# A change to a kernel

A Trainium2 kernel in raw Bass. Each change is traced through the code before it is run; then its result is given, and at the end why.

## The inputs

From the reference program:

~~~python
kernel_name = 'mk_metaformer_d2_conv_nhwc512_r4_d45907'
~~~

The reference program's inputs, by name, type and shape:

~~~text
x: float32 [8, 24, 24, 128]
L0_conv_wq_w: float32 [16, 128]
L0_conv_wq_b: float32 [16]
L0_conv_wk_w: float32 [16, 128]
L0_conv_wk_b: float32 [16]
L0_conv_wv_w: float32 [16, 128]
L0_conv_wv_b: float32 [16]
L0_conv_out_w: float32 [128, 16]
L0_conv_out_b: float32 [128]
L0_conv_w_bias_table: float32 [24, 24]
L0_ffn_router: float32 [128, 8]
L0_ffn_shared_gate: float32 [128, 64]
L0_ffn_shared_up: float32 [128, 64]
L0_ffn_shared_down: float32 [64, 128]
L0_ffn_W_gate: float32 [8, 128, 64]
L0_ffn_W_up: float32 [8, 128, 64]
L0_ffn_W_down: float32 [8, 64, 128]
L1_conv_Wq: float32 [128, 16]
L1_conv_Wk: float32 [128, 16]
L1_conv_Wv: float32 [128, 128]
L1_conv_gamma: float32 [1]
L1_ffn_switch_w: float32 [16, 128]
L1_ffn_switch_b: float32 [16]
L1_ffn_expert_w: float32 [16, 128, 128]
L1_ffn_expert_b: float32 [16, 128]
~~~

## The kernel

This version passes the check below. Parts that the changes do not touch are left out, as marked.

~~~python
from contextlib import ExitStack
import concourse.bass as bass
from concourse import mybir
F32 = mybir.dt.float32
F32R = mybir.dt.float32r
BF16 = mybir.dt.bfloat16
I32 = mybir.dt.int32
ALU = mybir.AluOpType
ACT = mybir.ActivationFunctionType
AX = mybir.AxisListType
B, S, C = 8, 24, 128
SS = S * S
N = B * SS
P = 128
NT = N // P
HID = 16
G96 = 4 * S
T96 = SS // G96
E2, H2 = 8, 64
NB2 = E2 // 2 + 1
# ... lines 21 to 24 left out
GT = 9
CH = 3 * P
HALF = SS // 2
NB_SS = -(-SS // P)
EPS_C, EPS_T = 1e-6, 1e-5
K_ID, K_TRI, K_ONE, K_DIAG, K_SEL, K_SGN, K_PRI, K_EB = 0, 128, 256, 384, 480, 992, 994, 1026
K_N = K_EB + 16
K_COLS = K_N + NT
class Steps:
    def __init__(self, eng, sem):
        self.eng, self.sem, self.base, self.n = eng, sem, 0, 0
    def did(self, ins):
        ins.then_inc(self.sem, 1)
        self.n += 1
    def wait(self):
        self.eng.wait_ge(self.sem, self.base + self.n)
# ... lines 41 to 46 left out
def metaformer_kernel(nc, A, out):
    ctx = ExitStack()
    with ctx:
        def sb(name, shape, dt=F32):
            return ctx.enter_context(nc.sbuf_tensor(name, shape, dt))
# ... lines 52 to 61 left out
        R = sb("R", [P, NT, C])
        konst = sb("konst", [P, K_COLS])
        ident = konst[:, K_ID:K_ID + P]
        xn = [sb(f"xn{p}", [P, GT, C]) for p in range(2)]
        NG = NT // GT
        st_all = sb("st", [P, NG, GT, 6])
        sm_all = sb("sm", [P, NG, 6, GT])
        rstd_all = sb("rstd", [P, NG, GT])
        st, sm, rstd = ([a[:, g] for g in range(NG)] for a in (st_all, sm_all, rstd_all))
        xTf = [sb(f"xTf{p}", [P, CH]) for p in range(2)]
# ... lines 72 to 78 stand in the diff
        slots = nc.dram_tensor("slots", [2 * SLOTS + N, C], F32, kind="Internal").ap()
        combine_w = nc.dram_tensor("combine_w", [E2, N], F32, kind="Internal").ap()
        def norm_stats(d, src, n, p, rows, eps, var_ok, mean=0.5):
            for t in range(n):
                ins = nc.vector.bn_stats(st[p][:rows, t, :], src[:, t, :])
            norm_moments(d, ins, n, p, rows, eps, var_ok, mean)
        def norm_moments(d, ins, n, p, rows, eps, var_ok, mean=0.5):
            moments(d, ins, st[p][:rows, 0:n, :], sm[p], n, rows, eps, var_ok, mean)
        def moments(d, ins, s, m, n, rows, eps, var_ok, mean):
            d.did(ins)
# ... lines 89 to 99 left out
            nc.vector.tensor_scalar(m[:rows, 5, :n], m[:rows, 3, :n], 1.0 / C, eps,
                                    ALU.mult, ALU.add).then_inc(var_ok, 1)
        NORM_STEPS = 7
        def norm_rstd(n, p, rows, rstd_ok):
            nc.gpsimd.tensor_tensor(rstd[p][:rows, :n], sm[p][:rows, 5, :n], neg_half[:rows, :n],
                                    ALU.pow).then_inc(rstd_ok, 1)
        def norm_apply(src, n, p, rows, xn_ok):
            for t in range(n):
                ins = nc.vector.tensor_scalar(xn[p][:rows, t, :], src[:, t, :], sm[p][:rows, 4, t:t + 1],
                                              rstd[p][:rows, t:t + 1], ALU.subtract, ALU.mult)
# ... lines 110 to 116 stand in the diff
        wstage = sb("wstage", [C, wcol + 2 * C])
        gu_w = [sb(f"gu_w{h}", [C, wcol + 2 * C], F32R) for h in range(2)]
        wd = sb("wd", [P, NB2, C])
# ... lines 120 to 122 left out
        gam = sb("gam", [P, 1])
        ew = sb("ew", [C, E1, C])
        eb = sb("eb", [P, E1, C])
# ... lines 126 to 132 stand in the diff
        local = ExitStack()
        ctx.callback(local.close)
        def lsb(name, shape, dt=F32):
            return local.enter_context(nc.sbuf_tensor(name, shape, dt))
        kvq = lsb("kvq", [G96, B, T96, 3 * HID])
        stage1 = ExitStack()
        ctx.callback(stage1.close)
        xall = stage1.enter_context(nc.sbuf_tensor("xall", [G96, B * T96, C], F32))
        NB1 = B * T96
        st1 = stage1.enter_context(nc.sbuf_tensor("st1", [G96, NB1, 6], F32))
# ... lines 143 to 157 left out
        ldt, ldk, ldo, ldr, lds = (sem(n) for n in "ldt ldk ldo ldr lds".split())
        with nc.Block() as block:
            @block.sync
            def _(sp):
                for b in range(B):
                    sp.dma_start(xall[:, T96 * b:T96 * (b + 1), :],
                                 A["x"][b].rearrange("(t r) w c -> (r w) t c", r=4)).then_inc(xa_in[b], 16)
                    if b == 0:
                        sp.dma_start(ident, A["konst"][:, K_ID:K_ID + P]).then_inc(ldi, 16)
                        sp.dma_start(wkvq[:], A["wkvq"]).then_inc(ldw, 16)
                    if b == 2:
                        sp.dma_start(bkvq[:], A["bkvq"].to_broadcast([G96, T96 * 3 * HID])).then_inc(ldb, 16)
                for k in range(4):
                    sp.dma_start(tabT[k * S:(k + 1) * S, :], A["tabT"]).then_inc(ldt, 16)
                sp.dma_start(konst[:, K_ID + P:], A["konst"][:, K_ID + P:]).then_inc(ldk, 16)
                sp.wait_ge(wo0, 1)
                sp.dma_start(wo[0:HID, :], A["woT"]).then_inc(ldo, 16)
                sp.dma_start(wo[32:33, :], A["ob"].rearrange("(o c) -> o c", o=1)).then_inc(ldo, 16)
                sp.dma_start(R[:], A["x"].rearrange("b h w c -> (b h w) c").rearrange(
                    "(t p) c -> p t c", p=P)).then_inc(ldr, 16)
                sp.dma_start(wstage[:], A["wstage"]).then_inc(lds, 16)
            @block.gpsimd
            def _(pool):
                nc.gpsimd.memset(wo[:], 0.0).then_inc(wo0, 1)
                nc.gpsimd.memset(neg_half[:], -0.5).then_inc(msk, 1)
                nc.gpsimd.memset(half1[:], -0.5).then_inc(msk, 1)
                nc.gpsimd.memset(ytok, 1.0).then_inc(msk, 1)
                pool.wait_ge(msk, 3)
                def add_bias(b):
                    pool.wait_ge(scl_ok, b + 1)
                    nc.gpsimd.tensor_tensor(kvq[:, b], scaled[b % 2][:].rearrange("p (t d) -> p t d", t=T96),
                                            bkvq[:].rearrange("p (t d) -> p t d", t=T96), ALU.add).then_inc(kvq_ok, 1)
# ... lines 190 to 201 left out
            def _(dve):
                d = Steps(dve, dve1)
                def variances(i):
                    for b in (2 * i, 2 * i + 1):
                        dve.wait_ge(xa_in[b], 16)
                        for t in range(T96 * b, T96 * (b + 1)):
                            ins = nc.vector.bn_stats(st1[:, t, :], xall[:, t, :])
# ... lines 209 to 221 left out
                def scale(b):
# ... lines 223 to 243 left out
            def _(pe):
# ... lines 245 to 268 left out
                nc.tensor.matmul(bank[7][:, :3 * HID], centre[:], wkvq[:], start=True, stop=True).then_inc(wc_ps, 1)
# ... lines 270 to 276 left out
            def _(act):
                def copy1(b):
# ... lines 279 to 281 left out
                    nc.scalar.activation(xaT[b % 2].rearrange("c (h n) -> c h n", h=2),
                                         psum[b % 2][:].rearrange("c (h n) -> c h n", h=2)[:, :, :HALF],
                                         ACT.Copy).then_inc(xaT_ok, 1)
                copy1(0)
                act.wait_ge(wc_ps, 1)
                nc.scalar.activation(wc[:], bank[7][:, :3 * HID], ACT.Copy).then_inc(wc_ok, 1)
# ... lines 288 to 298 left out
        mix_ps, qTs, y_ok, tok_ps, tok_ok = (sem(n) for n in "mix_ps qTs y_ok tok_ps tok_ok".split())
        y_in = sems("y_in")
        dve2 = sem("dve2")
        kv4 = kvq[:].rearrange("p b t (x d) -> p b t x d", x=3)
        split_h = sem("split_h")
        def btd(a):
# ... lines 305 to 310 stand in the diff
            @block.vector
            def _(dve):
# ... lines 313 to 315 left out
                for h in range(2):
                    nc.vector.tensor_tensor(half(ek, h), kv4[:, 4 * h:4 * h + 4, :, 0, :],
                                            kx[:].unsqueeze(1).to_broadcast([G96, 4, T96, HID]),
                                            ALU.subtract).then_inc(ksub, 1)
# ... lines 320 to 323 left out
                nc.vector.tensor_tensor(Wmix[:].rearrange("p (k i) -> p k i", k=4),
                                        konst[:G96, K_DIAG:K_DIAG + G96].rearrange("p (k i) -> p k i", k=4),
                                        tabT[:].unsqueeze(1).to_broadcast([G96, 4, S]), ALU.mult).then_inc(wmix, 1)
                for h in range(2):
                    dve.wait_ge(eks, h + 1)
                    nc.vector.tensor_tensor(half(ekv, h), half(ek, h), kv4[:, 4 * h:4 * h + 4, :, 1, :],
                                            ALU.mult).then_inc(ekvs, 1)
                for h in range(2):
# ... lines 332 to 337 left out
                    nc.vector.tensor_tensor(y[h], bank[3 * h + 1][:TD, :CH], m[:, 0], ALU.mult).then_inc(y_ok, 1)
            @block.scalar
            def _(act):
                act.wait_ge(ldt, 64)
                nc.scalar.activation(tabT[:], tabT[:], ACT.Exp).then_inc(tab, 1)
                nc.scalar.activation(btd(eq), kv4[:, :, :, 2, :], ACT.Exp, scale=-1.0).then_inc(eqs, 1)
                for h in range(2):
                    act.wait_ge(ksub, h + 1)
                    nc.scalar.activation(ek[:, 4 * h:4 * h + 4], ek[:, 4 * h:4 * h + 4], ACT.Exp).then_inc(eks, 1)
# ... lines 347 to 374 stand in the diff
                pe.wait_ge(dve2, 2)
                for h in range(2):
                    pe.wait_ge(ekvs, h + 1)
                    for b in range(4):
                        at = slice(b * G96, (b + 1) * G96)
                        nc.tensor.matmul(bank[3 * h][:TD, at], ek[:, 4 * h + b], Wmix[:], start=True, stop=True)
# ... lines 381 to 386 stand in the diff
        V = [sb(f"V{p}", [P, NB_SS, C + 1]) for p in range(2)]
        Q = [sb(f"Q{p}", [97, NB_SS * P], F32R) for p in range(3)]
# ... lines 389 to 401 left out
        xTH, xTL = wide1, wide2
        lm3, lg3 = sem("lm3"), sem("lg3")
        tr3, xt3, xl3 = (sem(n) for n in "tr3 xt3 xl3".split())
        dve3b, ex3, spl3, cps3, cH3, sl3 = (
            sem(n) for n in "dve3b ex3 spl3 cps3 cH3 sl3".split())
        wz3 = late_sem("wz3")
        cs, cin, cin0 = late_sems("cs", 3), late_sems("cin"), late_sem("cin_first")
# ... lines 409 to 415 stand in the diff
        CHUNKS = N // CH
        d8, ex8 = ([a[:, h * TH:(h + 1) * TH] for h in range(2)] for a in (
# ... lines 418 to 423 left out
        def first_max(d, v, oh, tmp, m):
            pri = konst[:, K_PRI:K_PRI + E2].unsqueeze(1).to_broadcast([P, TH, E2])
# ... lines 426 to 433 left out
        def choose(d, h, part):
            lg = lg2[:, h * TH:(h + 1) * TH, :]
            if part == 0:
                d.did(nc.vector.tensor_reduce(col[0][:], lg, AX.X, ALU.max))
                d.wait()
                nc.vector.tensor_tensor(d8[h], lg, wide(col[0]), ALU.subtract).then_inc(sl3, 1)
            elif part == 1:
                first_max(d, lg, w8[0], w8[2], col[0])
            elif part == 2:
                d.eng.wait_ge(sl3, h + 1)
# ... lines 444 to 450 left out
        def weigh(d, h):
            d.eng.wait_ge(ex3, h + 1)
# ... lines 453 to 457 left out
            nc.vector.tensor_tensor(weights[:, h * TH:(h + 1) * TH], w8[1][:], wide(col[1]),
                                    ALU.mult).then_inc(spl3, 1)
        cB = [pt_tiles[0][:, 0:E2 // 2, 0:CH], pt_tiles[1][:, 0:E2 // 2, P:P + CH]]
        def spread(sp, c, first=0, done=None):
            at = slice(CH * c, CH * (c + 1))
            by_half = combine_w[:, at].rearrange("(k two) n -> two k n", two=2)
            end = E2 // 2 if done is None else first + 1
            for half in range(2):
                sp.dma_start(cB[c % 2][H2 * half:H2 * (half + 1), first:end],
                             by_half[half:half + 1, first:end].to_broadcast([H2, end - first, CH])
                             ).then_inc(cin[c % 2] if done is None else done, 16)
        WB = (2, 3, 2, 3, 2) + EARLY * (4,)
        def store_weights(sp, first, end, done):
            at = slice(W_TILES[first][0] * P, W_TILES[end - 1][1] * P)
            sp.wait_ge(cH3, end)
            sp.dma_start(combine_w[:, at], cT[:, at]).then_inc(done, 16)
        def front_xT(n):
            return xTf[n % 2][:] if n < FRONT else sH[n % 2][:, :CH].bitcast(F32)
        def turn_bank(n):
            return bank[4 + n % 2 if n < FRONT else 4]
        def tiles3(n):
            return range(3 * n, 3 * n + 3)
# ... lines 480 to 488 stand in the diff
            nc.gpsimd.memset(zrow, 0.0).then_inc(z4, 1)
            pool.wait_ge(z4, 1)
            nc.gpsimd.memset(h4[0][H2:P], 0.0).then_inc(wz3, 1)
            pool.wait_ge(wz3, 2)
            rstd3(pool, 0)
# ... lines 494 to 499 stand in the diff
                                    bank[OUT_AT[n]][:, :CH].rearrange("p (t c) -> p t c", c=C),
                                    ALU.add).then_inc(tok_ok, 1)
        def stats3(dve, f, n):
            dve.wait_ge(tok_ok, n + 1)
# ... lines 504 to 510 stand in the diff
            nc.vector.tensor_tensor(xTL[:, at], turn_bank(n)[:, :CH], xTH[:, at].bitcast(F32),
                                    ALU.subtract).then_inc(xl3, 1)
        def keep_logits(dve, g):
# ... lines 514 to 526 stand in the diff
            for n in range(FRONT):
                residual3(dve, n)
                if n:
# ... lines 530 to 540 stand in the diff
            d = Steps(dve, dve3b)
# ... lines 542 to 564 stand in the diff
            if n >= 2:
                act.wait_ge(lm3, n - 1)
            nc.scalar.activation(front_xT(n), turn_bank(n)[:, :CH], ACT.Copy)
            nc.scalar.activation(xTH[:, CH * n:CH * (n + 1)], turn_bank(n)[:, :CH], ACT.Copy).then_inc(xt3, 1)
        def exponent3(act, h, at):
            act.wait_ge(sl3, h + 1)
# ... lines 571 to 576 stand in the diff
            normalised3(act, 2)
            for n in range(1, FRONT):
                copies3(act, n)
            exponent3(act, 0, 0)
        def weights_transposed(b):
            first, end = W_TILES[b]
            for t in range(first, end):
                last = nc.tensor.transpose(bank[WB[b]][:E2, (t - first) * P:(t - first + 1) * P], weights[:, t, :], ident)
            last.then_inc(cps3, 1)
        def project_out(pe, n):
            for t in range(3):
                last = nc.tensor.matmul(bank[OUT_AT[n]][:, t * P:(t + 1) * P],
                                        ytok[:, (3 * n + t) * P:(3 * n + t + 1) * P], wo[:],
# ... lines 590 to 599 stand in the diff
                pe.wait_ge(xl3, n)
            elif n >= 2:
                pe.wait_ge(xl3, n - 1)
            for t in tiles3(n):
                last = nc.tensor.transpose(turn_bank(n)[:, (t - 3 * n) * P:(t - 3 * n + 1) * P], xn[n // 3 % 2][:, t % GT, :], ident)
            last.then_inc(tr3, 1)
        def logits3(pe, n):
            pe.wait_ge(xt3, n + 1)
            if n >= FRONT:
                pe.wait_ge(xl3, n + 1)
# ... lines 610 to 614 left out
        def front_tensor(pe):
            pe.wait_ge(ldo, 32)
            for n in range(FRONT):
                if n in (0, CHUNKS // 2):
                    pe.wait_ge(y_in[n // (CHUNKS // 2)], 16 * T96)
# ... lines 620 to 637 stand in the diff
        y4 = [xTf[p][:] for p in range(2)]
        g_ps, u_ps, s_ok, t_ok, h_ok, dn, yS, zt, R_ok = (
            late_sem(n) for n in "g_ps u_ps s_ok t_ok h_ok dn yS zt R_ok".split())
# ... lines 641 to 646 left out
        hT, lT = wide1, wide2
# ... lines 648 to 657 left out
        def pair_unit(v):
            return v // (NB2 - 1) * NB2 + v % (NB2 - 1) + 1
# ... lines 660 to 664 left out
        JB = [(k * P, min(P, SS - k * P)) for k in range(NB_SS)]
        def energy_halves(u):
            return [j for j, (at, _) in enumerate(FIRST_E) if at == u]
# ... lines 668 to 681 stand in the diff
            sp.dma_start(K[q][0:64, :SS].bitcast(F32), sQK[n % 2][64:128, :].bitcast(F32)).then_inc(qk_in[n % 2], 16)
        def moe_gpsimd(pool):
                z = Steps(pool, k0)
# ... lines 685 to 692 left out
                for u in range(UNITS):
# ... lines 694 to 703 left out
                    nc.gpsimd.tensor_tensor(t4[v % 2], cB[c % 2][:, of_expert(u), :], s4[u % 2], ALU.mult).then_inc(t_ok, 1)
                    if u in RSTD3_AT:
                        rstd3(pool, RSTD3_AT[u])
                    elif u in RSTD_AT:
                        g = RSTD_AT.index(u)
                        pool.wait_ge(var5, g + 1)
                        norm_rstd(GT, g, P, rs5)
                    elif v > 8 and z.n < len(firsts) and u - 1 not in RSTD_AT:
                        ap, value = firsts[z.n]
                        pool.wait_ge(t_ok, v + 1)
                        z.did(nc.gpsimd.memset(ap.bitcast(F32), value))
                        z.wait()
# ... lines 716 to 721 stand in the diff
                sp.dma_start(ew[:], A["ew"]).then_inc(ld3, 16)
                sp.dma_start(eb[:], A["eb"].rearrange("(o e) c -> o e c", o=1).to_broadcast([P, E1, C])).then_inc(ld3, 16)
                sp.dma_start(ebr[:], A["eb"]).then_inc(ld3, 16)
# ... lines 725 to 728 left out
                store_weights(sp, 0, 1, cs[0])
                sp.wait_ge(cs[0], 16)
                spread(sp, 0, 0, cin0)
                spread(sp, 0, 1)
                store_weights(sp, 1, EARLY, cs[1])
                sp.wait_ge(cs[1], 16)
                spread(sp, 1)
# ... lines 736 to 744 stand in the diff
                        n = c - CHUNKS + 3
                        sp.wait_ge(k0, QK_FILLS)
                        sp.wait_ge(sth, 2 * (n + 1))
# ... lines 748 to 751 left out
        def moe_tensor(pe):
# ... lines 753 to 756 left out
                def feed(u):
# ... lines 758 to 764 left out
                    if not shared(u):
# ... lines 766 to 768 left out
                        else:
                            pe.wait_ge(cH3, EARLY)
                        product3(bank[2 + v % 2][:, :CH], slice((2 * k + 1) * P, (2 * k + 2) * P), tokens).then_inc(u_ps, 1)
                def down(u):
                    c, k = divmod(u, NB2)
# ... lines 774 to 781 stand in the diff
                    pe.wait_ge(xn5, 1)
                    if c:
                        pe.wait_ge(t_lo, c)
                    else:
                        pe.wait_ge(cH3, len(W_TILES))
                    for t in range(3):
                        last = nc.tensor.transpose(bank[4][:, t * P:(t + 1) * P], xn[0][:, 3 * c + t, :], ident)
                    last.then_inc(t_ps, 1)
                def first_qk(n, h):
# ... lines 791 to 798 left out
                    nc.tensor.matmul(o, gu_w[1][:, w], hT[:, at], start=False, stop=True).then_inc(qkh, 1)
                def first_energy(j):
# ... lines 801 to 807 left out
                    if b == 7:
                        pe.wait_ge(R_ok, u // NB2 - 1)
# ... lines 810 to 816 left out
                def back(c):
# ... lines 818 to 820 left out
                    else:
                        pe.wait_ge(tok_ok, CHUNKS)
                    if c < CHUNKS - 1 and halves_in(7, NB2 * (c + 1) + LAG + 1):
                        pe.wait_ge(eh_mx, halves_in(7, NB2 * (c + 1) + LAG + 1))
# ... lines 825 to 829 left out
                pe.wait_ge(tok_ok, 4)
                for u in range(UNITS + LAG):
# ... lines 832 to 835 left out
                    c, k = divmod(u - LAG - 1, NB2)
                    if k == 0 and c >= 1:
                        back(c - 1)
                    if u == 0:
                        pe.wait_ge(spl3, 1)
                        for b in range(EARLY):
# ... lines 842 to 857 stand in the diff
                        pe.wait_ge(spl3, 2)
                        pe.wait_ge(xl3, CHUNKS)
                        if b > EARLY:
                            pe.wait_ge(cH3, b)
                        weights_transposed(b)
                    if u in FIRST_T:
                        first_transposes(FIRST_T.index(u))
                    if u in FIRST_QK:
                        first_qk(*divmod(FIRST_QK.index(u), 2))
# ... lines 867 to 871 left out
        def moe_scalar(act):
                def silu(u):
                    act.wait_ge(g_ps, u + 1)
                    if u >= 2:
                        if shared(u - 2):
                            act.wait_ge(h_ok, u - 1)
                        else:
                            act.wait_ge(t_ok, pair(u - 2) + 1)
                    r = rows(u)
                    nc.scalar.activation(s4[u % 2][:r], bank[u % 2][:r, :CH], ACT.Silu).then_inc(s_ok, 1)
                def channels(c):
                    act.wait_ge(dn, NB2 * (c + 1))
                    if c >= 2:
                        act.wait_ge(zt, c - 1)
                    nc.scalar.activation(y4[c % 2], bank[5 + c % 2][:, :CH], ACT.Copy).then_inc(yS, 1)
                weights_copy(act, 0)
                silu(0)
                for b in range(1, EARLY):
                    weights_copy(act, b)
# ... lines 891 to 904 stand in the diff
                        c = FIRST_T.index(u)
                        act.wait_ge(t_ps, c + 1)
                        act.wait_ge(g_ps, 3 * NB2)
                        nc.scalar.activation(hT[:, c * CH:(c + 1) * CH], bank[4][:, :CH], ACT.Copy).then_inc(t_hi, 1)
                    if u in FIRST_QK:
                        j = FIRST_QK.index(u)
                        act.wait_ge(qkh, j + 1)
                        nc.scalar.activation(sH[j // 2][:, j % 2 * HALF:(j % 2 + 1) * HALF], bank[4][:, :HALF], ACT.Copy,
                                             scale=konst[:, K_SGN:K_SGN + 1]).then_inc(shh, 1)
                    if u == UNITS + 1:
                        act.wait_ge(mT, 1)
                        nc.scalar.activation(K[0][64:65, :SS], psum[1][0:1, :SS], ACT.Copy).then_inc(mH, 1)
# ... lines 917 to 919 left out
        def moe_vector(dve, d3, f3):
                def hidden(u):
                    if u >= 3:
                        dve.wait_ge(dn, u - 2)
                    if shared(u):
                        dve.wait_ge(s_ok, u + 1)
                        nc.vector.tensor_tensor(h4[u % 3][:H2], bank[u % 2][H2:P, :CH], s4[u % 2][:H2], ALU.mult).then_inc(h_ok, 1)
                    else:
                        dve.wait_ge(u_ps, pair(u) + 1)
                        dve.wait_ge(t_ok, pair(u) + 1)
                        nc.vector.tensor_tensor(h4[u % 3], bank[2 + pair(u) % 2][:, :CH], t4[pair(u) % 2],
                                                ALU.mult).then_inc(h_ok, 1)
# ... lines 932 to 936 left out
                def stats(g, part):
                    if part == 0:
                        dve.wait_ge(R_ok, 3 * (g + 1))
                    for t in range(3 * part, 3 * part + 3):
                        ins = nc.vector.bn_stats(st[g][:, t, :], R[:, GT * g + t, :])
                    if part == 2:
                        norm_moments(f, ins, GT, g, P, EPS_C, var5)
                def normalised(g, part):
                    if part == 0:
                        dve.wait_ge(rs5, g + 1)
                    for t in range(3 * part, 3 * part + 3):
                        ins = nc.vector.tensor_scalar(xn[g][:, t, :], R[:, GT * g + t, :], sm[g][:, 4, t:t + 1],
                                                      rstd[g][:, t:t + 1], ALU.subtract, ALU.mult)
                    if part == 2:
                        ins.then_inc(xn5, 1)
                def first_low(c):
                    dve.wait_ge(t_hi, c + 1)
                    at = slice(c * CH, (c + 1) * CH)
                    nc.vector.tensor_tensor(lT[:, at], bank[4][:, :CH], hT[:, at].bitcast(F32), ALU.subtract).then_inc(t_lo, 1)
                def first_stack(n, h):
                    dve.wait_ge(shh, 2 * n + h + 1)
                    at = slice(h * HALF, (h + 1) * HALF)
                    nc.vector.scalar_tensor_tensor(sQK[n][:, at], bank[4][:, :HALF], konst[:, K_SGN + 1:K_SGN + 2],
                                                   sH[n][:, at].bitcast(F32), ALU.mult, ALU.subtract).then_inc(sth, 1)
# ... lines 961 to 971 left out
                                            ALU.max).then_inc(mx0, 1)
                f = Steps(dve, dve5)
# ... lines 974 to 984 stand in the diff
                        if CHOOSE_AT[u] == 0:
                            dve.wait_ge(lg3, NG)
                        choose(d3, 1, CHOOSE_AT[u])
                    if u == WEIGH_AT:
                        weigh(d3, 1)
                    c, k = divmod(u - LAG - 2, NB2)
# ... lines 991 to 1005 left out
                    if u == UNITS - 7:
                        nc.vector.tensor_copy(tri[:], konst[:, K_TRI:K_TRI + P]).then_inc(k6, 1)
                        nc.vector.tensor_copy(ones[:], konst[:, K_ONE:K_ONE + P]).then_inc(k6, 1)
# ... lines 1009 to 1085 left out
        def i_blocks(n):
            g, odd = n // 2, n % 2
# ... lines 1088 to 1117 left out
        with nc.Block() as block:
            @block.gpsimd
            def _(pool):
                front_gpsimd(pool)
                moe_gpsimd(pool)
                for g in range(BEFORE, NG):
# ... lines 1124 to 1129 left out
                    for t in range(GT):
                        ins = nc.gpsimd.tensor_scalar(xn[p][:, t, :], R[:, GT * g + t, :], sm[p][:, 4, t:t + 1],
# ... lines 1132 to 1169 left out
            def _(sp):
# ... lines 1171 to 1202 left out
            def _(dve):
# ... lines 1204 to 1224 left out
                def attended(n, ks):
                    blocks = i_blocks(n)
                    dve.wait_ge(pv, NB_SS * n + ks[-1] + 1)
                    for k in ks:
                        _, m, _, lo = blocks[k]
# ... lines 1230 to 1233 left out
                    for k in ks:
                        _, m, tile, lo = blocks[k]
# ... lines 1236 to 1341 left out
                f3 = Steps(dve, dve3)
# ... lines 1343 to 1346 left out
                for n in range(B):
                    stats = n + 2 if n in (0, 1) else behind(n, 3)
                    for k in range(NB_SS):
# ... lines 1350 to 1355 left out
                        if stats is not None and k < 3:
# ... lines 1357 to 1362 left out
                            for t in range(3 * k, 3 * k + 3):
                                to = st[stats % 2][:, t, :] if stats < 2 or n < 2 else stT[:, t, :]
                                ins = nc.vector.bn_stats(to, R[:, GT * stats + t, :])
# ... lines 1366 to 1394 left out
                def stats_tail(first, end):
                    for t in range(first, end):
                        ins = nc.vector.bn_stats(stT[:, t - FIRST2, :], R[:, t, :])
# ... lines 1398 to 1421 left out
                def combine(part):
                    dve.wait_ge(ga8[part], 16 * 3)
                    for t in range(3 * part, 3 * part + 3):
                        ins = nc.vector.scalar_tensor_tensor(R[:, t, :], fetched[t // GT][:, t % GT, :], prob[:, t:t + 1],
# ... lines 1426 to 1454 left out
                def add_expert_bias(first, end, b, done, last=True):
                    dve.wait_ge(b9, done)
                    dve.wait_ge(s9, count)
                    ins = nc.vector.tensor_tensor(R[:, first:end, :], R[:, first:end, :],
# ... lines 1459 to 1497 left out
            def _(act):
# ... lines 1499 to 1516 left out
                for n in range(B):
                    g = behind(n, 4)
                    for k in range(NB_SS):
# ... lines 1520 to 1542 left out
                        if g is not None and k < 3:
# ... lines 1544 to 1546 left out
                            for t in range(3 * k, 3 * k + 3):
                                ins = nc.scalar.activation(xn_buffer(g)[:, t, :], R[:, GT * g + t, :], ACT.Identity,
                                                           bias=nmr[g % 2][:, t:t + 1], scale=rstd[g % 2][:, t:t + 1])
                            ins.then_inc(xn6, 1)
                        if k == 3 and 0 <= n < B:
# ... lines 1552 to 1554 left out
                            for kk, (_, m) in enumerate(JB):
                                at = kk // 4 * 512 + kk % 4 * C
                                ins = nc.scalar.activation(V[n % 2][:m, kk, :C], psum[2][:m, at:at + C], ACT.Copy,
                                                           scale=gam[:m])
# ... lines 1559 to 1568 left out
                def normalise_tail(c):
                    first, end = TAIL[c]
                    for t in range(first, end):
                        i = t - FIRST2
                        ins = nc.scalar.activation(tail_xn(t), R[:, t, :], ACT.Identity, bias=nmrT[:, i:i + 1],
                                                   scale=rstdT[:, i:i + 1])
# ... lines 1575 to 1618 left out
            def _(pe):
# ... lines 1620 to 1934 left out
~~~

## The check

Each version is built for the chip and then run in the instruction-level simulator with its race detector on. The run must end, and the outputs must be finite and agree with the reference within bounds. A version can fail by a data race, a semaphore race, a deadlock, NaN or inf, wrong values, a read of memory that it has not written, or a refusal by the build. The simulator fills memory that was never written with NaN and refuses most reads of bytes that still belong to an earlier tile. The race detector takes semaphore waits and drains, with what follows from them, as order. Queue order serves between TensorE's matmuls and transposes, except in the row-tile case below; on another engine it does not order a compute instruction's write after an earlier compute instruction's read, whatever the distance. It also counts as data races, when nothing orders them, two engines on one PSUM bank and 32-partition quadrant, reads included; two matmuls from different row tiles of one tiling mode into one bank and quadrant; and two Pool instructions in which different Q7 cores both read or both write the same 16 partitions, the cores being counted from each operand's start partition. A wait on an engine's compute instruction covers its earlier compute instructions. Most reads of SBUF or PSUM bytes last written under another tensor's name are refused, padding included.

## Change 1, to the kernel above

~~~diff
--- before.py
+++ after.py
@@ -72,7 +72,7 @@
         wide0 = sb("wide0", [P, 2 * NB_SS * NB_SS * P])
         wide1 = sb("wide1", [P, N], F32R)
         wide2 = sb("wide2", [P, N], F32R)
-        ytok = wide2[0:33, :].bitcast(F32)
+        ytok = wide2[:].bitcast(F32)
         neg_half = sb("neg_half", [P, 13])
         psum = [ctx.enter_context(nc.psum_tensor(f"ps{j}", [P, 1024], F32)) for j in range(4)]
         bank = [psum[j // 2][:, (j % 2) * 512:(j % 2) * 512 + 512] for j in range(8)]
@@ -110,7 +110,7 @@
             ins.then_inc(xn_ok, 1)
         wkvq = sb("wkvq", [C, 3 * HID])
         bkvq = sb("bkvq", [G96, T96 * 3 * HID])
-        wo = sb("wo", [33, C])
+        wo = sb("wo", [P, C])
         tabT = sb("tabT", [G96, S])
         Wmix = sb("Wmix", [G96, G96])
         wcol = 2 * NB2 * P - P
@@ -126,7 +126,7 @@
         ebr = sb("ebr", [E1, C])
         NXE = 9
         xe_all = sb("xe_all", [P, NXE * CH])
-        nmr3 = [sb(f"nmr3_{g}", [P, GT]) for g in range(NG)]
+        nmr3 = sb("nmr3", [P, GT])
         W_QK, W_V = wcol, wcol + C
         ld = sem("ld")
         ld2 = sem("ld2")
@@ -305,6 +305,13 @@
             return a[:].rearrange("p b (t d) -> p b t d", t=T96)
         def half(a, h):
             return a[:, 4 * h:4 * h + 4].rearrange("p b (t d) -> p b t d", t=T96)
+        def lay_out_y(eng, h, odd):
+            eng.wait_ge(y_ok, h + 1)
+            for t in range(odd, T96, 2):
+                to = ytok[0:HID, :].rearrange("d (b t n) -> d b t n", b=B, t=T96)
+                eng.dma_start(to[:, 4 * h:4 * h + 4, t, :],
+                              y[h][t * HID:(t + 1) * HID, :].rearrange("d (b n) -> d b n", b=4)
+                              ).then_inc(y_in[h], 16)
         var3, rs3, dve3, nm3 = (sem(n) for n in "var3 rs3 dve3 nm3".split())
         xna, xnd, ld3 = sem("xna"), sem("xnd"), late_sem("ld3")
         with nc.Block() as block:
@@ -347,28 +354,15 @@
                 for h in range(2):
                     act.wait_ge(mix_ps, h + 1)
                     nc.scalar.activation(mt[:, 2 * h], bank[3 * h + 2][:TD, :CH], ACT.Copy).then_inc(qTs, 1)
-                for h in range(2):
-                    act.wait_ge(y_ok, h + 1)
-                    for t in range(1, T96, 2):
-                        to = ytok[0:HID, :].rearrange("d (b t n) -> d b t n", b=B, t=T96)
-                        act.dma_start(to[:, 4 * h:4 * h + 4, t, :],
-                                      y[h][t * HID:(t + 1) * HID, :].rearrange("d (b n) -> d b n", b=4)
-                                      ).then_inc(y_in[h], 16)
-                    if h == 0:
-                        act.wait_ge(lds, 16)
-                        nc.scalar.activation(gu_w[0][:], wstage[:], ACT.Copy).then_inc(split_h, 1)
+                lay_out_y(act, 0, 1)
+                act.wait_ge(lds, 16)
+                nc.scalar.activation(gu_w[0][:], wstage[:], ACT.Copy).then_inc(split_h, 1)
             @block.sync
             def _(sp):
                 sp.dma_start(wd[:, 0:NB2 - 1, :], A["wd"].rearrange("(k p) c -> p k c", p=P)).then_inc(ld2, 16)
                 sp.dma_start(wd[0:H2, NB2 - 1, :], A["wd_s"]).then_inc(ld2, 16)
                 sp.dma_start(rt2[:], A["rt2"]).then_inc(ld2, 16)
-                for h in range(2):
-                    sp.wait_ge(y_ok, h + 1)
-                    for t in range(0, T96, 2):
-                        to = ytok[0:HID, :].rearrange("d (b t n) -> d b t n", b=B, t=T96)
-                        sp.dma_start(to[:, 4 * h:4 * h + 4, t, :],
-                                     y[h][t * HID:(t + 1) * HID, :].rearrange("d (b n) -> d b n", b=4)
-                                     ).then_inc(y_in[h], 16)
+                lay_out_y(sp, 0, 0)
             @block.tensor
             def _(pe):
                 pe.wait_ge(wmix, 1)
@@ -381,6 +375,8 @@
                         nc.tensor.matmul(bank[3 * h + 1][:TD, at], ekv[:, 4 * h + b], Wmix[:], start=True, stop=True)
                         last = nc.tensor.transpose(bank[3 * h + 2][:TD, at], eq[:, 4 * h + b], ident[:G96, :G96])
                     last.then_inc(mix_ps, 1)
+                for _ in range(6):
+                    nc.tensor.matmul(bank[6], ident, konst[:, :512], start=True, stop=True)
         local.close()
         BEFORE = 2
         var5, rs5, xn5, dve5, k0 = (late_sem(n) for n in "var5 rs5 xn5 dve5 k0".split())
@@ -409,7 +405,7 @@
         cT = lsb("cT", [E2, N])
         TH = NT // 2
         FRONT = TH // 3
-        OUT_AT = (6, 7, 0, 1, 6, 7, 6, 7, 4, 5, 6, 7)
+        OUT_AT = (6, 7, 0, 1, 6, 7, 6, 7, 1, 7, 6, 7)
         LOGIT_AT = [bank[2][:, :GT * E2], bank[3][:, :GT * E2]] + 2 * [bank[4][:, CH:CH + GT * E2]]
         W_TILES = [(h * TH + t, h * TH + min(t + 4, TH)) for h in range(2) for t in range(0, TH, 4)]
         EARLY = len(W_TILES) // 2
@@ -480,9 +476,9 @@
         def rstd3(pool, g):
             pool.wait_ge(var3, g + 1)
             norm_rstd(GT, g, P, rs3)
-            if g != 1:
+            if g == 0:
                 pool.wait_ge(rs3, g + 1)
-                nc.gpsimd.tensor_tensor(nmr3[g][:], sm[g][:, 4, :], rstd[g][:], ALU.mult).then_inc(nm3, 1)
+                nc.gpsimd.tensor_tensor(nmr3[:], sm[g][:, 4, :], rstd[g][:], ALU.mult).then_inc(nm3, 1)
         def front_gpsimd(pool):
             nc.gpsimd.memset(wd[H2:P, NB2 - 1, :], 0.0).then_inc(wz3, 1)
             pool.wait_ge(wz3, 1)
@@ -494,6 +490,7 @@
             rstd3(pool, 1)
             for h in range(2):
                 pool.wait_ge(y_in[h], 16 * T96)
+            rstd3(pool, 2)
         def residual3(dve, n):
             dve.wait_ge(tok_ps, n + 1)
             nc.vector.tensor_tensor(R[:, 3 * n:3 * n + 3, :], R[:, 3 * n:3 * n + 3, :],
@@ -504,7 +501,7 @@
             for t in tiles3(n):
                 ins = nc.vector.bn_stats(st[t // GT][:, t % GT, :], R[:, t, :])
             if n % 3 == 2:
-                norm_moments(f, ins, GT, n // 3, P, EPS_T, var3, mean=0.5 if n // 3 == 1 else -0.5)
+                norm_moments(f, ins, GT, n // 3, P, EPS_T, var3, mean=-0.5 if n < 3 else 0.5)
         def low_halves3(dve, n):
             dve.wait_ge(xt3, n + 1)
             at = slice(CH * n, CH * (n + 1))
@@ -514,13 +511,17 @@
             dve.wait_ge(lm3, 3 * (g + 1))
             nc.vector.tensor_copy(lg2[:, GT * g:GT * (g + 1), :],
                                   LOGIT_AT[g].rearrange("p (t e) -> p t e", e=E2)).then_inc(lg3, 1)
+        def apply(dve, n):
+            g = n // 3
+            dve.wait_ge(rs3, g + 1)
+            if g >= 2:
+                dve.wait_ge(tr3, 3 * (g - 1))
+            for t in tiles3(n):
+                i = t % GT
+                ins = nc.vector.tensor_scalar(xn[g % 2][:, i, :], R[:, t, :], sm[g][:, 4, i:i + 1],
+                                              rstd[g][:, i:i + 1], ALU.subtract, ALU.mult)
+            ins.then_inc(xnd, 1)
         def front_vector(dve, f):
-            def apply(n):
-                dve.wait_ge(rs3, 2)
-                for t in tiles3(n):
-                    ins = nc.vector.tensor_scalar(xn[1][:, t - GT, :], R[:, t, :], sm[1][:, 4, t - GT:t - GT + 1],
-                                                  rstd[1][:, t - GT:t - GT + 1], ALU.subtract, ALU.mult)
-                ins.then_inc(xnd, 1)
             dve.wait_ge(split_h, 1)
             nc.vector.tensor_tensor(gu_w[1][:], wstage[:], gu_w[0][:].bitcast(F32), ALU.subtract).then_inc(wlo, 1)
             dve.wait_ge(ldr, 16)
@@ -530,11 +531,17 @@
                     stats3(dve, f, n - 1)
             stats3(dve, f, FRONT - 1)
             low_halves3(dve, 0)
+            residual3(dve, 6)
             low_halves3(dve, 1)
+            stats3(dve, f, 6)
             for n in range(3, FRONT):
-                apply(n)
-            for n in range(2, FRONT):
-                low_halves3(dve, n)
+                apply(dve, n)
+            low_halves3(dve, 2)
+            residual3(dve, 7)
+            low_halves3(dve, 3)
+            stats3(dve, f, 7)
+            low_halves3(dve, 4)
+            low_halves3(dve, 5)
             keep_logits(dve, 0)
             keep_logits(dve, 1)
             dve.wait_ge(lg3, 2)
@@ -542,23 +549,19 @@
             for part in range(4):
                 choose(d, 0, part)
             weigh(d, 0)
-            for n in range(FRONT, FRONT + 3):
-                residual3(dve, n)
-                stats3(dve, f, n)
+            residual3(dve, 8)
+            stats3(dve, f, 8)
+            apply(dve, 6)
             return d
         def weights_copy(act, b):
             first, end = W_TILES[b]
             act.wait_ge(cps3, b + 1)
             nc.scalar.activation(cT[:, first * P:end * P], bank[WB[b]][:E2, :(end - first) * P], ACT.Copy).then_inc(cH3, 1)
         def normalised3(act, n):
-            g = n // 3
-            act.wait_ge(nm3, 1 if g == 0 else g)
-            if g >= 2:
-                act.wait_ge(tr3, 3 * (g - 1))
+            act.wait_ge(nm3, 1)
             for t in tiles3(n):
-                i = t % GT
-                ins = nc.scalar.activation(xn[g % 2][:, i, :], R[:, t, :], ACT.Identity,
-                                           bias=nmr3[g][:, i:i + 1], scale=rstd[g][:, i:i + 1])
+                ins = nc.scalar.activation(xn[0][:, t, :], R[:, t, :], ACT.Identity,
+                                           bias=nmr3[:, t:t + 1], scale=rstd[0][:, t:t + 1])
             ins.then_inc(xna, 1)
         def copies3(act, n):
             act.wait_ge(tr3, n + 1)
@@ -571,6 +574,7 @@
             nc.scalar.activation(ex8[h], d8[h], ACT.Exp).then_inc(ex3, 1)
             nc.scalar.activation(once[0:1, at:at + 1], konst[0:1, K_ID:K_ID + 1], ACT.Silu)
         def front_scalar(act):
+            lay_out_y(act, 1, 1)
             normalised3(act, 0)
             normalised3(act, 1)
             copies3(act, 0)
@@ -590,10 +594,10 @@
                                         start=True, stop=True)
             last.then_inc(tok_ps, 1)
         def turned3(pe, n):
-            if n // 3 == 1:
+            if n < 3:
+                pe.wait_ge(xna, n + 1)
+            else:
                 pe.wait_ge(xnd, n - 2)
-            else:
-                pe.wait_ge(xna, n + 1 if n < 3 else n - 2)
             if n == 9:
                 pe.wait_ge(lg3, 3)
             if n >= FRONT:
@@ -620,18 +624,18 @@
                 if n >= 4:
                     pe.wait_ge(tok_ok, n - 3)
                 project_out(pe, n)
+            for n in (6, 7, 8):
+                pe.wait_ge(tok_ok, n - 1 if n < 8 else 4)
+                project_out(pe, n)
             pe.wait_ge(ld2, 16 * LOADS2)
+            pe.wait_ge(split_h, 1)
             for n in range(FRONT):
                 turned3(pe, n)
                 if n:
                     logits3(pe, n - 1)
+                for _ in range(2):
+                    nc.tensor.matmul(bank[0][:, :CH], gu_w[0][:, :P], gu_w[0][:, :CH], start=True, stop=True)
             logits3(pe, FRONT - 1)
-            pe.wait_ge(y_in[1], 16 * T96)
-            pe.wait_ge(tok_ok, FRONT)
-            project_out(pe, 6)
-            project_out(pe, 7)
-            pe.wait_ge(xl3, FRONT - 1)
-            project_out(pe, 8)
         s4 = [wstage[:, q * CH:(q + 1) * CH] for q in range(2)]
         t4 = [xe_all[:, q * CH:(q + 1) * CH] for q in range(2)]
         h4 = [xe_all[:, (2 + q) * CH:(3 + q) * CH] for q in range(3)]
@@ -668,14 +672,18 @@
         def halves_in(b, u):
             return max((j + 1 for j, (at, b_) in enumerate(FIRST_E) if b_ == b and at < u), default=0)
         FILLS, QK_FILLS = 27, 15
-        LATE_W = (19, 20, 21, 22, 23)
-        TURN_AT = {5: 6, 6: 7, 7: 8, 10: 9, 11: 10, 12: 11}
-        LOGITS_AT = {u + 1: n for u, n in TURN_AT.items()}
-        NORMAL_AT = {u - 1: n for u, n in TURN_AT.items()}
-        RSTD3_AT = {2: 2, 7: 3}
-        KEEP_AT = {9: 2, 14: 3}
-        CHOOSE_AT = {14: 0, 15: 1, 16: 2, 17: 3}
-        EXP_AT, WEIGH_AT = 15, 18
+        LATE_W = (22, 23, 24, 25, 26)
+        TURN_AT = {2: 6, 4: 7, 6: 8, 11: 9, 13: 10, 15: 11}
+        LOGITS_AT = {u + 2: n for u, n in TURN_AT.items()}
+        COPY_AT = {u - 1: n for u, n in TURN_AT.items()}
+        LOW_AT = {u - 2: n for u, n in TURN_AT.items()}
+        OUT_STEPS = {1: (9, 10), 4: (11,)}
+        RESIDUAL_AT = {1: 9, 3: 10, 5: 11}
+        NORMAL_AT = {0: 7, 2: 8, 8: 9, 10: 10, 12: 11}
+        RSTD3_AT = {7: 3}
+        KEEP_AT = {8: 2, 16: 3}
+        CHOOSE_AT = {16: 0, 17: 1, 18: 2, 19: 3}
+        EXP_AT, WEIGH_AT = 17, 20
         def rows_to(sp, n):
             q = n % 3
             sp.dma_start(Q[q][0:64, :SS].bitcast(F32), sQK[n % 2][0:64, :].bitcast(F32)).then_inc(qk_in[n % 2], 16)
@@ -716,6 +724,7 @@
                 assert z.n == len(firsts) == FILLS
                 z.wait()
         def moe_sync(sp):
+                lay_out_y(sp, 1, 0)
                 sp.dma_start(rt1[:], A["rt1"]).then_inc(ld3, 16)
                 sp.dma_start(rb1[:], A["rb1"].rearrange("(o e) -> o e", o=1).to_broadcast([P, E1])).then_inc(ld3, 16)
                 sp.dma_start(gam[:], A["gam"].rearrange("(o e) -> o e", o=1).to_broadcast([P, 1])).then_inc(ld3, 16)
@@ -736,9 +745,13 @@
                 for c in range(2, CHUNKS // 2):
                     sp.wait_ge(t_ok, (NB2 - 1) * (c - 1))
                     spread(sp, c)
-                store_weights(sp, EARLY, len(W_TILES), cs[2])
+                store_weights(sp, EARLY, EARLY + 1, cs[2])
                 sp.wait_ge(cs[2], 16)
-                for c in range(CHUNKS // 2, CHUNKS):
+                sp.wait_ge(t_ok, (NB2 - 1) * (CHUNKS // 2 - 1))
+                spread(sp, CHUNKS // 2)
+                store_weights(sp, EARLY + 1, len(W_TILES), cs[2])
+                sp.wait_ge(cs[2], 32)
+                for c in range(CHUNKS // 2 + 1, CHUNKS):
                     sp.wait_ge(t_ok, (NB2 - 1) * (c - 1))
                     spread(sp, c)
                     if c in (CHUNKS - 3, CHUNKS - 2):
@@ -774,8 +787,8 @@
                     o, q = bank[5 + c % 2][:, :CH], u % 3
                     if k == 0 and c >= 2:
                         pe.wait_ge(yS, c - 1)
-                    if k == 0 and c < 2:
-                        pe.wait_ge(tok_ok, 10 + c)
+                    if k == 0 and c == 1:
+                        pe.wait_ge(tok_ok, 11)
                     pe.wait_ge(h_ok, u + 1)
                     nc.tensor.matmul(o, wd[:, of_expert(u), :], h4[q], start=k == 0, stop=k == NB2 - 1).then_inc(dn, 1)
                 def first_transposes(c):
@@ -842,16 +855,14 @@
                             if b >= 2:
                                 pe.wait_ge(cH3, b - 1)
                             weights_transposed(b)
-                        pe.wait_ge(xl3, FRONT)
-                        project_out(pe, 9)
-                        for n in (10, 11):
-                            pe.wait_ge(tok_ok, n - 3)
-                            project_out(pe, n)
+                        pe.wait_ge(tok_ok, 9)
+                    for n in OUT_STEPS.get(u, ()):
+                        if n == 11:
+                            pe.wait_ge(tok_ok, 10)
+                        project_out(pe, n)
                     if u in LOGITS_AT:
                         logits3(pe, LOGITS_AT[u])
                     if u in TURN_AT:
-                        if TURN_AT[u] == FRONT:
-                            pe.wait_ge(tok_ok, 9)
                         turned3(pe, TURN_AT[u])
                     if u in LATE_W:
                         b = EARLY + LATE_W.index(u)
@@ -891,14 +902,12 @@
                 for u in range(UNITS + LAG + 1):
                     if u + 1 < UNITS:
                         silu(u + 1)
-                    if u in NORMAL_AT:
-                        normalised3(act, NORMAL_AT[u])
-                    if u in TURN_AT:
-                        copies3(act, TURN_AT[u])
+                    if u in COPY_AT:
+                        copies3(act, COPY_AT[u])
                     if u == EXP_AT:
                         exponent3(act, 1, 0)
-                    if u in LATE_W:
-                        weights_copy(act, EARLY + LATE_W.index(u))
+                    if u + 1 in LATE_W:
+                        weights_copy(act, EARLY + LATE_W.index(u + 1))
                     if u + 1 == UNITS:
                         nc.scalar.activation(once[0:1, 1:2], konst[0:1, K_ID:K_ID + 1], ACT.Exp)
                     if u in FIRST_T:
@@ -974,11 +983,13 @@
                 for u in range(UNITS + 1):
                     if u < UNITS:
                         hidden(u)
-                    if u in (0, 1, 2):
-                        residual3(dve, 9 + u)
-                        stats3(dve, f3, 9 + u)
-                    if u in TURN_AT:
-                        low_halves3(dve, TURN_AT[u])
+                    if u in LOW_AT:
+                        low_halves3(dve, LOW_AT[u])
+                    if u in NORMAL_AT:
+                        apply(dve, NORMAL_AT[u])
+                    if u in RESIDUAL_AT:
+                        residual3(dve, RESIDUAL_AT[u])
+                        stats3(dve, f3, RESIDUAL_AT[u])
                     if u in KEEP_AT:
                         keep_logits(dve, KEEP_AT[u])
                     if u in CHOOSE_AT:
~~~

### Trace

1. Hunks, in order.
- `ytok` grows from 33 to 128 partitions of `wide2`; `wo` grows to `[P, C]`; `nmr3` becomes one tensor.
- `lay_out_y(eng, h, odd)` replaces the inline y DMAs. Half 0 stays in the second block. Half 1 moves to `front_scalar` and `moe_sync`.
- Six matmuls go into bank 6 in the second block.
- `OUT_AT` entries 8 and 9 become 1 and 7.
- `rstd3` makes nmr3 only for g 0, and Pool calls `rstd3(pool, 2)` in its front part.
- The `norm_moments` mean sign changes; `apply` moves to DVE for chunks 3 to 11.
- `front_vector` is reordered; `normalised3` serves only group 0; `turned3` waits on xna or xnd.
- `front_tensor` projects 6, 7 and 8 early, adds two bank 0 matmuls per chunk and drops its closing waits.
- The MoE tables move, along with their PE, ACT and DVE uses; `store_weights` for the late half splits in two on `cs[2]`; the down wait is narrowed.

2. `ytok` and `wo` widening. Pool runs `memset(wo[:], 0.0)` and `memset(ytok, 1.0)`. The DMAs, behind `wo0`, fill wo rows 0 to 15 and row 32. The new rows therefore contribute 1.0 times 0.0 to the product. `low_halves3(n)` overwrites chunk n of `wide2` only after xt3, which follows tr3, the normalisation, `tok_ok` and `tok_ps` of that chunk, so the widened read is finished by then. Values hold.

3. Bank 6 matmuls. Do they read konst before it has landed? PE waits `wmix`, whose DVE producer reads `K_DIAG` columns. The DVE lines that would hold the ldk wait are left out, but the same DMA brings every column from 128 up, so that producer needs it too. 512 fp32 columns fill exactly one bank. The mix work uses banks 0 to 5, and the later writer of bank 6, `project_out(0)`, is also on PE with K of 128. No fault shows.

4. Bank 0 matmuls in the turned loop. `split_h` is waited before `gu_w[0]` is read, and the width of 1408 covers 384. Bank 0 last held projection 2, read by `residual3(2)`. PE has waited `tok_ok` 6 by projection 7, so that read is over.

5. Projections 6, 7 and 8. TH is 18 and FRONT is 6; N is 4608, CH is 384 and CHUNKS is 12. The unchanged lines are `for n in range(FRONT):` and `if n in (0, CHUNKS // 2): pe.wait_ge(y_in[n // (CHUNKS // 2)], 16 * T96)`. With n from 0 to 5, only n = 0 matches (0, 6), so PE waits for `y_in[0]` at 96 and nothing else here. The deleted block held `pe.wait_ge(y_in[1], 16 * T96)` ahead of `project_out(pe, 6)`. The new loop has `pe.wait_ge(tok_ok, n - 1 if n < 8 else 4)`, which gives 5, 6 and 4, and then the projection. Question: does anything else order the half 1 DMAs before it?

6. Which bytes are involved? `project_out(pe, 6)` reads `ytok` tiles 18 to 20, columns 2304 to 2687. `lay_out_y(…, 1, …)` writes `to[:, 4:8, t, :]`, batches 4 to 7, columns 2304 to 4607, rows 0 to 15. These overlap. ACT issues its three DMAs at the start of `front_scalar`, and SP issues three at the start of `moe_sync`, both in the third block where PE also runs. The barrier between blocks therefore cannot cover them.

7. Indirect order through `tok_ok`. Counts 5 and 6 come from `residual3(4)` and `residual3(5)` on DVE. Before them DVE waits on split_h, ldr, tok_ps and its own statistics steps, none of which follows `y_in[1]`. Pool waits both `y_in` only after `rstd3(pool, 1)`, and nothing PE has consumed before projection 6 comes from beyond that point. The `ldo` wait concerns wo. No path leads from the DMA completion to this read. The Trainium skill's DMA page says data has landed only once the full increment has arrived and been waited for, and issue from another queue gives nothing. The read and the write are unordered, and the values may come from the memset's 1.0.

8. The source of those DMAs. `y` is defined in lines left out, and `local.close()` comes before the third block. Whether its bytes are reused early cannot be told from the print. Pool waits both `y_in` before its later memsets.

9. Bank 1 for projection 8. `residual3(3)` is over by `tok_ok` 6. The next writer should be the gate of unit 1, and the u = 0 step now has `pe.wait_ge(tok_ok, 9)`. Where `feed` is called is left out, but bank use `u % 2` at u = 0 is bank 0. Projections 9 and 11 share bank 7, separated by `tok_ok` 10. Projection 10 in bank 6 is released by `tok_ok` 11 before down for c = 1. Bank 5 of the turned chunks is released through xl3 ahead of h_ok. No conflict appears.

10. New step tables. DVE at 0 runs `low_halves3(6)`, which waits for ACT at 1, which waits for PE at 2. PE at 2 needs h_ok 1, already given, and xnd 4 from `apply(dve, 6)`. DVE at 2 in the same way waits for PE at 4, where the down step needs hidden(4 - LAG). The definition of LAG is left out; a value of 2 or more leaves no cycle. `keep_logits` of group 3 at DVE 16 waits for logits at PE 17 under the same condition. `apply` 9 at DVE 8 needs rs3 4, made at Pool 7 from var3 at DVE 5.

11. `xn` reuse. `apply` for group 2 waits `tr3` 3 and for group 3 waits `tr3` 6, after the old chunks' transposes. The mean sign of -0.5 for `n < 3` matches group 0, which alone still uses the bias form.

12. `cs[2]`: the first store is waited at 16 before the second is issued, and 32 is then waited. W_TILES[5] is (18, 22), which covers chunk 6. `spread` 6 overwrites `cB[0]` after t_ok 20, so chunk 4 is finished with it. This is ordered.

13. Weighing. The missing `y_in[1]` wait stands on every schedule as an unordered DMA write and TensorE read of `wide2` in the front part. It precedes any consequence in the outputs, and wrong values would only follow from it. A deadlock would need a LAG of 1, which is not shown. The forecast is a data race, reported on `ytok` between the half 1 layout DMAs and `project_out(pe, 6)`.

Verdict before the run: it fails with a data race (chance of passing: 4 in 100).

### Result

The version failed with a data race.

~~~text
RaceCondition: Single-core race (core 0)
READ(wide2) without proper synchronization with prior op WRITE(wide2) that updates y_in1 to 16, but this READ only waited on y_in1 >= 0. The prior op is SDMA packets on HWDGE queue of SP (qSPDynamicHW) engines 0,1,2,3,4,5,6,7,8,9,10,11,12,13,14,15 (#26 on engine 0).
Prior Instruction I-1027 :  SP DMACopy wait:S[y_ok]>=2 out=[dt.float32@wide2_set+2304:[[4608, 16], [576, 4], [1, 96]]] in=[dt.float32@xe_all_set+384:[[3456, 16], [96, 4], [1, 96]]] queue=qSPDynamicHW mode=Copy oob_is_err=True cce_op=AluOpType.bypass single_packet=False ant_dge_precooked=False  update:S[y_in1]+=16
Current Instruction I-3491 :  PE Matmult wait:S[tok_ok]>=5 out=[dt.float32@ps3_set:[[1024, 128], [1, 128]]] in=[dt.float32@wo_set:[[128, 128], [1, 128]], dt.float32@wide2_set+2304:[[4608, 128], [1, 128]]] start_tensor_calc=True stop_tensor_calc=True tile_size=(128, 128) tile_position=(0, 0) 
~~~

## Trying a fix

Steps 5 to 7 found this fault: I-1027 is the SP layout DMA raising `y_in1`, and I-3491 is `project_out(pe, 6)` with its `tok_ok` 5 wait. The dropped `y_in[1]` wait must return before projection 6; it then covers 7 to 11 too.

~~~diff
--- before.py
+++ after.py
@@ -625,4 +625,5 @@
                     pe.wait_ge(tok_ok, n - 3)
                 project_out(pe, n)
+            pe.wait_ge(y_in[1], 16 * T96)
             for n in (6, 7, 8):
                 pe.wait_ge(tok_ok, n - 1 if n < 8 else 4)
~~~

Three DMAs from ACT and three from SP raise `y_in[1]` to 96, the full count that PE now awaits, so every half 1 row has landed before projection 6. Both issuers need only `y_ok` 2 from the second block, so no cycle is visible, provided SP likely enters `moe_sync` first. The remaining risk is a second fault in the moved step tables or the reassigned banks, where `LAG` and some neighbouring lines are left out. Chance of passing: 85 in 100.

The patched version passed the check.

The run confirms that the wait ended the race and that no other fault blocked the patched version, which was not run on a chip. It cures the fault. Projections 6 to 8 keep their new place ahead of the transposes: PE holds them, and the transposes behind them, until half 1 has landed. No earlier half 1 read shows in the printed lines. That SP enters `moe_sync` first, and ACT `front_scalar`, rested on left-out lines.

## Why change 1 failed

The deciding rule is from the DMA engines page of the Trainium skill: data has landed only at the full semaphore increment. Before the change, PE awaited all of `y_in[1]` just ahead of its first half 1 projection. The residual counts do not stand in for that wait, since chunks 4 and 5 use half 0. A chip could be harmed too: PE could read the memset's 1.0 in rows 0 to 15 and project wrong values (not run).

The trace in hindsight. Steps 5 to 7 decided it, and they hold: the missing wait, the overlapping columns and the lack of a path through `tok_ok`. One entry in step 1 is false: it says that `apply` moves to DVE for chunks 3 to 11, but the old `front_vector` already applied chunks 3 to 5 on DVE, so only chunks 6 to 11 move there. The verdict does not rest on it. Steps 8 and 10 rested on left-out lines. The message names the DMA source as `xe_all`, so the question of reuse in step 8 was real; `t4[1]` has those columns, and Pool waits both `y_in` before its MoE work. The patched version settles, for the simulator, the doubt about `LAG` in step 10: it keeps the step tables and it ended.

To carry over. When work for later chunks is hoisted and its block removed, list each wait that block held and check that every DMA-filled range now read is still ordered behind a wait or a drain that proves that DMA complete, here a wait for its full count, either on the reading engine or on an engine whose later signal the reader awaits. A loop guard such as `n in (0, CHUNKS // 2)` should be run by hand against the loop's real range.
